# A change to a kernel

A Trainium2 kernel in raw Bass. Each change is traced through the code before it is run; then its result is given, and at the end why.

## The inputs

From the reference program:

~~~python
kernel_name = 'mk_prb_d1_jaxref_r4_b30741'
_drawn_inputs = setup_inputs
def setup_inputs(seed: int=0):
    np.random.seed(seed)
    _w = jnp.asarray
    def _L0_attn_setup():
        import jax, jax.numpy as jnp
        import numpy as np
        import math
        D_MODEL = 256
        NUM_HEADS = 16
        def alibi_slopes(num_heads):
            x = (2 ** 8) ** (1.0 / num_heads)
            return jnp.array([1.0 / x ** (i + 1) for i in range(num_heads)], dtype=jnp.float32)
        key = jax.random.key(seed)
        k1, k2 = jax.random.split(key)
        x = jax.random.normal(k1, (4, 512, D_MODEL), dtype=jnp.float32)
        W_kqv = jax.random.normal(k2, (3 * D_MODEL, D_MODEL), dtype=jnp.float32) * (1.0 / math.sqrt(D_MODEL))
        return {'x': x, 'W_kqv': W_kqv}
    _L0_attn_in = _L0_attn_setup()
    def _L0_ffn_setup():
        import jax, jax.numpy as jnp
        import numpy as np
        B, S, D = (1, 512, 256)
        E, K, F = (8, 2, 352)
        NS = 2
        SCALE = 2.5
        def _swiglu_mlp(x, wg, wu, wd):
            return jax.nn.silu(x @ wg) * (x @ wu) @ wd
        key = jax.random.key(seed)
        ks = jax.random.split(key, 8)
        s = 0.02
        return {'hidden_states': jax.random.normal(ks[0], (B, S, D), jnp.float32), 'gate_w': jax.random.normal(ks[1], (E, D), jnp.float32) * s, 'w_gate': jax.random.normal(ks[2], (E, D, F), jnp.float32) * s, 'w_up': jax.random.normal(ks[3], (E, D, F), jnp.float32) * s, 'w_down': jax.random.normal(ks[4], (E, F, D), jnp.float32) * s, 'sw_gate': jax.random.normal(ks[5], (D, F * NS), jnp.float32) * s, 'sw_up': jax.random.normal(ks[6], (D, F * NS), jnp.float32) * s, 'sw_down': jax.random.normal(ks[7], (F * NS, D), jnp.float32) * s}
    _L0_ffn_in = _L0_ffn_setup()
    _d = {'L0_attn_x': _L0_attn_in['x'], 'L0_attn_W_kqv': _L0_attn_in['W_kqv'], 'L0_ffn_gate_w': _L0_ffn_in['gate_w'], 'L0_ffn_w_gate': _L0_ffn_in['w_gate'], 'L0_ffn_w_up': _L0_ffn_in['w_up'], 'L0_ffn_w_down': _L0_ffn_in['w_down'], 'L0_ffn_sw_gate': _L0_ffn_in['sw_gate'], 'L0_ffn_sw_up': _L0_ffn_in['sw_up'], 'L0_ffn_sw_down': _L0_ffn_in['sw_down']}
    _x0 = _d['L0_attn_x']
    _d['L0_attn_x'] = jax.random.normal(jax.random.fold_in(jax.random.key(seed), 1), (8, 1024, 256), dtype=_x0.dtype)
    del _x0
    return _d
def setup_inputs(seed=0):
    import zlib
    import numpy as np
    out = dict(_drawn_inputs(seed))
    spreads = {}
    factors = {}
    for name, (base, spread) in spreads.items():
        noise = np.random.default_rng([zlib.crc32(name.encode()), seed]).standard_normal(out[name].shape)
        drawn = base * np.exp(spread * noise) if base else spread * noise
        out[name] = jnp.asarray(drawn.astype(out[name].dtype))
    for name, factor in factors.items():
        out[name] = (out[name] * factor).astype(out[name].dtype)
    return out
~~~

## The kernel

This version passes the check below. Parts that the changes do not touch are left out, as marked.

~~~python
from contextlib import ExitStack
import numpy as np
import concourse.bass as bass
from concourse import mybir
F32 = mybir.dt.float32
F32R = mybir.dt.float32r
I32 = mybir.dt.int32
ALU = mybir.AluOpType
ACT = mybir.ActivationFunctionType
AX = mybir.AxisListType
ds = bass.ds
P = 128
B, S, D = 8, 1024, 256
T = B * S
H, HD = 16, 16
E, F = 8, 352
NS = 2
EA = E + NS
KD = D // P
FC = [128, 128, 96]
NBLK = T // P
TT = 512
TB = TT // P
NT = T // TT
MOE_TILES = 2 * T // P + E
EPS = 1e-5
ROUTE_SCALE = 2.5
GU = 2 * F
DN = len(FC) * D
GROUPS = B * H // 4
GH = 4
HQ = S // 2
NK = S // P
VW = 32
S1_ROWS = 3 * HD + 2
S2_ROWS = 3 * HD + 3
def hold(eng, sem, value, passed):
    eng.wait_ge(sem, value).then_inc(passed, 1)
class Chain:
    def __init__(self, eng, sem, base=0, passed=None):
        self.eng, self.sem, self.base, self.passed, self.k = eng, sem, base, passed, 0
    def link(self, ins):
        ins.then_inc(self.sem, 1)
        self.k += 1
        if self.passed is None:
            self.eng.wait_ge(self.sem, self.base + self.k)
        else:
            hold(self.eng, self.sem, self.base + self.k, self.passed)
def steps(eng, n, unroll, emit, apart=1, lead=1):
    turns = (n - lead - apart) // unroll
    for j in range(lead):
        emit(j, j % unroll, j // unroll, j == 0, False)
    with eng.Fori(0, turns) as i:
        for u in range(lead, lead + unroll):
            emit(i * unroll + u, u % unroll, i + u // unroll, False, False)
    for j in range(lead + turns * unroll, n):
        emit(j, j % unroll, j // unroll, False, j == n - 1)
def build(nc, x, wqkv, gate_wt, w_gate, w_up, w_down, sw_gate, sw_up, sw_down, ident_in, tri_in, ali, out):
    with ExitStack() as kernel_ctx:
        def dram(name, shape, dt=F32):
            return nc.dram_tensor(name, shape, dt, kind="Internal").ap()
# ... lines 62 to 71 left out
        def sb(name, shape, dt=F32):
            return kernel_ctx.enter_context(nc.sbuf_tensor(name, shape, dt))
# ... lines 74 to 82 left out
        with ExitStack() as early_ctx:
            def sb(name, shape, dt=F32):
                return early_ctx.enter_context(nc.sbuf_tensor(name, shape, dt))
# ... lines 86 to 95 left out
def expert_parts(staging, gu, dn, n_all, e):
    gu32, dn32 = staging
    wg = [w[:].rearrange("p (k e f) -> p k e f", k=KD, e=n_all)[:, :, e] for w in gu]
    return [(gu32[:], *wg)] + [(dn32[0:r, c0:c1], *(w[0:r, e * DN + c0:e * DN + c1] for w in dn))
                               for r, c0, c1 in ((P, 0, 2 * D), (FC[2], 2 * D, 3 * D))]
def load_expert(eng, staging, g, u, d, landed):
    gu32, dn32 = staging
    eng.dma_start(gu32[:, :, 0:F], g.rearrange("(k p) f -> p k f", p=P)).then_inc(landed, 16)
    eng.dma_start(gu32[:, :, F:2 * F], u.rearrange("(k p) f -> p k f", p=P)).then_inc(landed, 16)
    eng.dma_start(dn32[:, 0:2 * D].rearrange("p (c d) -> p c d", c=2),
                  d[0:2 * P].rearrange("(c p) d -> p c d", p=P)).then_inc(landed, 16)
    eng.dma_start(dn32[0:FC[2], 2 * D:3 * D], d[2 * P:F]).then_inc(landed, 16)
def stage(nc, ctx, keep):
    def sb(name, shape, dt=F32):
        return ctx.enter_context(nc.sbuf_tensor(name, shape, dt))
    def ps(name, shape, dt=F32):
        return ctx.enter_context(nc.psum_tensor(name, shape, dt))
    def sem(name):
        return keep["ctx"].enter_context(nc.semaphore(name))
    return sb, ps, sem
def project(nc, keep, scratch, x, wqkv, gate_wt, sw_gate, sw_up, sw_down, ident_in, tri_in, ali):
    with ExitStack() as ctx:
# ... lines 118 to 177 left out
        def _(pool):
# ... lines 179 to 182 left out
            def load(n, u):
                pool.dma_start(x_sb[u][:], at(xr, n)).then_inc(s[f"x_in{u}"], 16)
            def store(n, u):
                hold(pool, s["xn_ready"], n + 1, s["passed"])
                pool.dma_start(at(xnr, n), xn[u][:]).then_inc(s[f"xn_st{u}"], 16)
# ... lines 188 to 193 left out
            g.iota(em8[:], [[1, E]], base=-E, channel_multiplier=0,
                   allow_small_or_imprecise_dtypes=True).then_inc(s["iota_done"], 1)
            g.iota(region[:], [[T, E]], base=0, channel_multiplier=0,
                   allow_small_or_imprecise_dtypes=True).then_inc(s["iota_done"], 1)
            g.iota(keep["token"][:], [[P, NBLK]], base=0, channel_multiplier=1).then_inc(s["iota_done"], 1)
            g.memset(zeros, 0).then_inc(s["pool_pro"], 1)
# ... lines 200 to 202 left out
            def power(n):
                hold(pool, s["ve_ready"], n + 1, s["passed"])
                g.tensor_tensor(root[:], ve[:], half[:], ALU.pow).then_inc(s["pow_ready"], 1)
# ... lines 206 to 209 left out
            def tile(n, u, turn, first, last):
                if not (isinstance(n, int) and n + 2 >= NT):
                    power(n + 2)
                    store(n + 2, u)
                    if not (isinstance(n, int) and n + 4 >= NT):
                        load(n + 4, u)
# ... lines 216 to 222 left out
        def _(dve):
            v = nc.vector
            pro = Chain(dve, s["dve_pro"])
            LN_LINKS = 6
            def moments(n, u, turn):
                c = Chain(dve, s["dve_ln"], n * LN_LINKS, s["passed"])
                dve.wait_ge(s[f"x_in{u}"], 16 * (turn + 1))
                for b in range(TB):
                    last = v.bn_stats(stats[:, b], x_sb[u][:, b])
                c.link(last)
                for b in range(TB):
                    last = v.bn_aggr(mv[:, b], stats[:, b])
                c.link(last)
                v.tensor_scalar(ve[:], mv[:, :, 1], EPS, None, ALU.add).then_inc(s["ve_ready"], 1)
                return c
# ... lines 238 to 254 left out
            def split_x(n, u):
                dve.wait_ge(s["xt_hi_ok"], n + 1)
                v.tensor_tensor(xt_lo[u][:], p_xt[:], xt_hi[u][:].bitcast(F32), ALU.subtract).then_inc(s["xt_lo_ok"], 1)
# ... lines 258 to 283 left out
            def pick_top(src, k):
                c.link(v.tensor_reduce(top[:], src, AX.X, ALU.max))
                c.link(v.tensor_tensor(cmp_a[:], src, wide(top), ALU.is_equal))
                c.link(v.tensor_tensor(cmp_b[:], cmp_a[:], em, ALU.mult))
                c.link(v.tensor_reduce(pick[:, k], cmp_b[:], AX.X, ALU.min))
                c.link(v.tensor_tensor(chosen[:, k], em, wide(pick[:, k]), ALU.is_equal))
# ... lines 290 to 310 left out
            def split_x(n, u):
                act.wait_ge(s["xt_ps"], n + 1)
                a.copy(xt_hi[u][:], p_xt[:]).then_inc(s["xt_hi_ok"], 1)
# ... lines 314 to 335 left out
        def _(pe):
            t = nc.tensor
            pe.wait_ge(s["const_in"], 32)
            def turn_x(n, u):
                pe.wait_ge(s["xn_ready"], n + 1)
                for b in range(TB):
                    for k in range(KD):
                        last = t.transpose(p_xt[:, k, b * P:(b + 1) * P], xn[u][:, b, k * P:(k + 1) * P], ident[:])
                last.then_inc(s["xt_ps"], 1)
            turn_x(0, 0)
            pe.wait_ge(s["dve_pro"], 2)
            def products(dst, lhs, rhs):
                n = 0
                for k in range(KD):
                    for a, b in ((0, 0), (0, 1), (1, 0)):
                        last = t.matmul(dst, lhs[a](k), rhs[b](k), start=(n == 0), stop=(n == 3 * KD - 1))
                        n += 1
                return last
# ... lines 354 to 372 left out
            chosen_by = both[:].rearrange("p e n -> p (e n)")
            t.matmul(p_qk[0][:], tri[:], chosen_by, start=True, stop=True)
            t.matmul(p_qk[1][:], ones[:], chosen_by, start=True, stop=True).then_inc(s["cnt_ps"], 1)
def experts(nc, keep, scratch, x, w_gate, w_up, w_down):
    with ExitStack() as ctx:
# ... lines 378 to 382 left out
        XB = 4
# ... lines 384 to 404 left out
        def stream(name, more):
            ns = (more + " x_in0 x_in1 x_in2 x_in3 xt_ps xt_hi xt_lo gate_ps up_ps gated h_ok "
                  "ht_ps ht_hi ht_lo y_ps y_free y_st0 y_st1 y_st2 y_st3")
            return {n: sem(f"{name}_{n}") for n in ns.split()}
        sh, rt = stream("sh", "r_in0 r_in1 r_in2 r_in3"), stream("rt", "id_in0 id_in1 id_in2 id_in3")
        def io(eng, q, n, src, dst, ids_of=None, residual=None):
            def load(j, u, free):
                if free is not None:
                    eng.wait_ge(q["xt_ps"], free)
                if ids_of is None:
                    eng.dma_start(x_sb[u][:], src[ds(j * P, P)]).then_inc(q[f"x_in{u}"], 16)
                else:
                    blk = eng.value_load(ids_of[0:1, ds(j, 1)], min_val=0, max_val=E * T // P - 1)
                    eng.dma_start(ids[u][:], src[ds(blk * P, P)]).then_inc(q[f"id_in{u}"], 16)
            for i in range(XB):
                eng.sem_inc(q[f"y_st{i}"], 16)
            for j in range(XB - 1):
                load(j, j, None)
            def load_residual(j, u, turn):
                eng.wait_ge(q[f"y_st{u}"], 16 * (turn + 1))
                eng.dma_start(y_sb[u][:], residual[ds(j * P, P)]).then_inc(q[f"r_in{u}"], 16)
            if residual is not None:
                load_residual(0, 0, 0)
                load_residual(1, 1, 0)
            def step(j, u, turn, first, last):
                if isinstance(j, int) and j > 4:
                    if j + XB - 1 < n:
                        load(j + XB - 1, (u + XB - 1) % XB, j)
                else:
                    load(j + XB - 1, (u + XB - 1) % XB, None if first else j)
                if not first:
                    store(j - 1, (u - 1) % XB)
                if residual is not None and not (isinstance(j, int) and j + 2 >= n):
                    load_residual(j + 2, (u + 2) % XB, turn + (u + 2) // XB)
            def store(j, u):
                eng.wait_ge(q["y_free"], j + 2)
                eng.dma_start(dst[ds(j * P, P)], y_sb[u][:]).then_inc(q[f"y_st{u}"], 16)
            steps(eng, n, XB, step, apart=XB - 1)
            store(n - 1, (n - 1) % XB)
            for i in range(XB):
                eng.wait_ge(q[f"y_st{i}"], 16 * (n // XB + 1))
        TILE_LINKS = 9
        def tables(c):
# ... lines 448 to 467 left out
        def _(pool):
            g = nc.gpsimd
            g.memset(one8[:], 1.0).then_inc(s["pool_pro"], 1)
            g.iota(tile_no[:], [[1, MOE_TILES]], base=0, channel_multiplier=0,
                   allow_small_or_imprecise_dtypes=True).then_inc(s["pool_pro"], 1)
            with pool.Fori(0, NT) as n:
                g.tensor_copy(slot_c[:], keep["slot_i"][:, :, ds(n * TB, TB)]).then_inc(s["copied"], 1)
                g.tensor_copy(token_c[:], keep["token"][:, ds(n * TB, TB)]).then_inc(s["copied"], 1)
# ... lines 476 to 494 left out
            def step(j, u, turn, first, last):
                hold(pool, rt[f"id_in{u}"], 16 * (turn + 1), s["passed"])
                g.indirect_dma_start(x_sb[u][:], None, scratch["xn"],
                                     bass.IndirectOffsetOnAxis(ids[u][:], 0)).then_inc(rt[f"x_in{u}"], 16)
            steps(pool, MOE_TILES, XB, step)
        def pe_stream(pe, q, n, subs, gu, dn, gu_off, dn_off):
            t = nc.tensor
            n_exp = NS if subs == NS else E
            def turn_x(j, u, turn):
                pe.wait_ge(q[f"x_in{u}"], 16 * (turn + 1))
                for k in range(KD):
                    last = t.transpose(p_x[:, k], x_sb[u][:, k * P:(k + 1) * P], ident[:])
                last.then_inc(q["xt_ps"], 1)
            def project_up(j, u, off, up):
                i = 0
                for k in range(KD):
                    for a, b in ((0, 0), (0, 1), (1, 0)):
                        ins = t.matmul((p_gate, p_up)[up][:, 0:F], xt[a][u % 2][:, k],
                                       gu[b][:, ds(off + (k * n_exp * GU + up * F), F)],
                                       start=(i == 0), stop=(i == 3 * KD - 1))
                        i += 1
                ins.then_inc(q["up_ps" if up else "gate_ps"], 1)
            def turn_h(job):
                pe.wait_ge(q["h_ok"], job + 1)
                for c, rows in enumerate(FC):
                    ins = t.transpose(p_h[0:rows, c], h_sb[:, c * P:c * P + rows], ident[:])
                ins.then_inc(q["ht_ps"], 1)
            def down(j, sub, par, off):
                pe.wait_ge(q["ht_lo"], subs * j + sub + 1)
                if sub == 0:
                    pe.wait_ge(q["y_free"], j + 1)
                i, all_ = 0, 3 * len(FC)
                for c, rows in enumerate(FC):
                    for a, b in ((0, 0), (0, 1), (1, 0)):
                        last = t.matmul(p_y[:, 0:D], ht[a][par][0:rows, c], dn[b][0:rows, ds(off + c * D, D)],
                                        start=(i == 0 and sub == 0), stop=(i == all_ - 1 and sub == subs - 1))
                        i += 1
                if sub == subs - 1:
                    last.then_inc(q["y_ps"], 1)
            def step(j, u, turn, first, last):
                if first:
                    turn_x(0, 0, 0)
                for sub in range(subs):
                    job = subs * j + sub
                    if not (isinstance(job, int) and job < 2):
                        jd = j - (2 // subs)
                        down(jd, sub, job_parity(subs, u % 2, sub), dn_off(pe, jd, sub))
                    off = gu_off(pe, j, sub)
                    if not (first and sub == 0):
                        turn_h(job - 1)
                    if sub == 0:
                        pe.wait_ge(q["xt_lo"], j + 1)
                    project_up(j, u, off, 0)
                    if sub == 0 and not last:
                        turn_x(j + 1, (u + 1) % XB, turn + (1 if u == XB - 1 else 0))
                    project_up(j, u, off, 1)
            steps(pe, n, XB, step, lead=2)
            jobs = subs * n
            for job in (jobs - 2, jobs - 1):
                if job == jobs - 1:
                    turn_h(job)
                j, sub = divmod(job, subs)
                down(j, sub, job % 2, dn_off(pe, j, sub))
        def job_parity(subs, par, sub):
            return par if subs == 1 else sub
        def act_stream(act, q, n, subs):
            a = nc.scalar
            def split_x(j, par):
                act.wait_ge(q["xt_ps"], j + 1)
                a.copy(xt[0][par][:], p_x[:]).then_inc(q["xt_hi"], 1)
            def step(j, u, turn, first, last):
                par = u % 2
                if first:
                    split_x(0, 0)
                for sub in range(subs):
                    job = subs * j + sub
                    act.wait_ge(q["gate_ps"], job + 1)
                    a.activation(gated[:], p_gate[:, 0:F], ACT.Silu).then_inc(q["gated"], 1)
                    if sub == 0 and not last:
                        split_x(j + 1, 1 - par)
                    act.wait_ge(q["ht_ps"], job + 1)
                    jp = job_parity(subs, par, sub)
                    a.copy(ht[0][jp][:, 0:2], p_h[:, 0:2])
                    a.copy(ht[0][jp][0:FC[2], 2], p_h[0:FC[2], 2]).then_inc(q["ht_hi"], 1)
            steps(act, n, XB, step)
        def dve_stream(dve, q, n, subs):
            v = nc.vector
            def split_x(j, par):
                dve.wait_ge(q["xt_hi"], j + 1)
                v.tensor_tensor(xt[1][par][:], p_x[:], xt[0][par][:].bitcast(F32), ALU.subtract).then_inc(q["xt_lo"], 1)
            def finish(j, u, turn):
                dve.wait_ge(q["y_ps"], j + 1)
                if subs == NS:
                    dve.wait_ge(q[f"r_in{u}"], 16 * (turn + 1))
                    v.tensor_tensor(y_sb[u][:], p_y[:, 0:D], y_sb[u][:], ALU.add).then_inc(q["y_free"], 1)
                else:
                    dve.wait_ge(q[f"y_st{u}"], 16 * (turn + 1))
                    v.tensor_copy(y_sb[u][:], p_y[:, 0:D]).then_inc(q["y_free"], 1)
            dve.sem_inc(q["y_free"], 1)
            def step(j, u, turn, first, last):
                par = u % 2
                if first:
                    split_x(0, 0)
                for sub in range(subs):
                    job = subs * j + sub
                    if sub == 0 and not last:
                        split_x(j + 1, 1 - par)
                    dve.wait_ge(q["gated"], job + 1)
                    dve.wait_ge(q["up_ps"], job + 1)
                    v.tensor_tensor(h_sb[:], p_up[:, 0:F], gated[:], ALU.mult).then_inc(q["h_ok"], 1)
                    if sub == 0 and not first:
                        finish(j - 1, (u - 1) % XB, turn - (1 if u == 0 else 0))
                    dve.wait_ge(q["ht_hi"], job + 1)
                    jp = job_parity(subs, par, sub)
                    v.tensor_tensor(ht[1][jp][:, 0:2], p_h[:, 0:2], ht[0][jp][:, 0:2].bitcast(F32), ALU.subtract)
                    v.tensor_tensor(ht[1][jp][0:FC[2], 2], p_h[0:FC[2], 2], ht[0][jp][0:FC[2], 2].bitcast(F32),
                                    ALU.subtract).then_inc(q["ht_lo"], 1)
                if last:
                    finish(j, u, turn)
            steps(dve, n, XB, step)
        @block.sync
        def _(sp):
            io(sp, sh, NBLK, scratch["xn"], scratch["base"], None, x)
            sp.wait_ge(s["tiles_ready"], 1)
            sp.wait_ge(s["scat"], 16 * 2 * NBLK)
            io(sp, rt, MOE_TILES, scratch["lists"], scratch["yr"], blk_i)
        @block.vector
        def _(dve):
            v = nc.vector
            c = Chain(dve, s["tab"])
            dve.wait_ge(s["pool_pro"], 2)
            c.link(v.tensor_scalar(nt_f[:], count[:], float(P - 1), None, ALU.add))
            c.link(v.tensor_copy(nt_i[:], nt_f[:]))
            c.link(v.tensor_scalar(nt_i[:], nt_i[:], 7, None, ALU.arith_shift_right))
            c.link(v.tensor_copy(nt_f[:], nt_i[:]))
            c.link(v.tensor_tensor_scan(end[:], one8[:], nt_f[:], 0.0, ALU.mult, ALU.add))
            c.link(v.tensor_tensor(base[:], end[:], nt_f[:], ALU.subtract))
            c.link(v.tensor_scalar(adj[:], em8[:], float(T // P), float(T // P * E), ALU.mult, ALU.add))
            c.link(v.tensor_tensor(adj[:], adj[:], base[:], ALU.subtract))
            c.link(v.tensor_scalar(back[:], adj[:], float(-P), None, ALU.mult))
            assert c.k == TILE_LINKS
            dve_stream(dve, sh, NBLK, NS)
            dve_stream(dve, rt, MOE_TILES, 1)
        @block.scalar
        def _(act):
            act_stream(act, sh, NBLK, NS)
            act_stream(act, rt, MOE_TILES, 1)
        @block.tensor
        def _(pe):
            pe_stream(pe, sh, NBLK, NS, keep["shared_gu"], keep["shared_dn"],
                      lambda pe, j, sub: sub * GU, lambda pe, j, sub: sub * DN)
            pe.wait_ge(s["split"], 6 * E)
            pe.wait_ge(s["tiles_ready"], 1)
            def offset(row, most):
                return lambda pe, j, sub: pe.value_load(w_off_i[0:1, row, ds(j, 1)], min_val=0, max_val=most)
            pe_stream(pe, rt, MOE_TILES, 1, wgu, wdn, offset(0, (E - 1) * GU), offset(1, (E - 1) * DN))
def attend(nc, keep, scratch, out):
    with ExitStack() as ctx:
        sb, ps, sem = stage(nc, ctx, keep)
        ident, logits, pick, slot, em8 = (keep[k] for k in ("ident", "logits", "pick", "slot", "em8"))
        NB_OP = 3
        PAIRS = GH // 2
        k_op = [sb(f"k_op{i}", [P, PAIRS, S], F32R) for i in range(NB_OP)]
        q_op = [sb(f"q_op{i}", [P, PAIRS, S], F32R) for i in range(NB_OP)]
        v_op = [sb(f"v_op{i}", [P, NK, GH * VW]) for i in range(NB_OP)]
        probs = [sb(f"probs{i}", [P, GH, HQ]) for i in range(4)]
        part = [sb(f"part{i}", [P, 2, 2, 4]) for i in range(2)]
        neg = [sb(f"neg{i}", [P, 8], F32R) for i in range(2)]
        m_row = [sb(f"m_row{i}", [8, P], F32R) for i in range(4)]
        o_sb = [sb(f"o_sb{i}", [P, HQ]) for i in range(2)]
        rec = sb("rec", [P, 4, GH])
        att = sb("att", [P, 2 * NK, D])
        base_c = [sb(f"base_c{i}", [P, D]) for i in range(2)]
        y_c = [[sb(f"y_c{k}{i}", [P, D]) for i in range(2)] for k in range(2)]
        fin = sb("fin", [P, 3, NK, D])
        slot_i = sb("yslot_i", [P, 2, NBLK], I32)
        col_i = [sb(f"col_i{i}", [P, 2], I32) for i in range(2)]
        col_w = [sb(f"col_w{i}", [P, 2]) for i in range(2)]
        wts = sb("wts", [P, 2, NBLK])
        ex, cmp_ = (fin[:, 0, 2 * i:2 * i + 2].rearrange("p q d -> p (q d)").rearrange("p (n e) -> p n e", e=E)
                    for i in range(2))
        t64, z64 = sb("t64", [P, NBLK]), sb("z64", [P, NBLK])
        p1 = [ps(f"p1_{i}", [P, 2, 512]) for i in range(2)]
        p2 = [ps(f"p2_{i}", [P, 512]) for i in range(3)]
        p_o = ps("p_o", [P, HQ])
        names = ("passed ones_in init s1_ps s1_read neg_ok s2_ps s2_read pv_done o_ok rec_ok sub_ok "
                 "ex_ok w_ready dve_w pool_c o_st0 o_st1 c_ok base_in0 base_in1 yg_in0 yg_in1 fin_base fin_y "
                 "dve_f fin_ok fin_st")
        s = {n: sem("t_" + n) for n in names.split()}
        k_in = [sem(f"t_k_in{u}") for u in range(NB_OP)]
        v_in = [sem(f"t_v_in{u}") for u in range(NB_OP)]
        m_in = [sem(f"t_m_in{c}") for c in range(4)]
        UNITS = 2 * NK * GH
        HALF = UNITS // 2
        MAX_UNITS = UNITS // 2
        CHUNK = 8
        CHUNKS = MAX_UNITS // CHUNK
        TURN_AT = {2 * CHUNK * c + 21: c for c in range(CHUNKS - 1)}
        OWN_TURN = 5
        OUT_COPY, OUT_TURN = 3, 13
        OUT_ENTRY = (OUT_TURN + 1) // 2
        SIDE = HQ // 2
        R1 = MAX_UNITS + 2
        R2 = UNITS + CHUNKS
        K_LOAD = 14
        def ring1(g, first):
            return MAX_UNITS if first else g * R1 + (MAX_UNITS - 1)
        def bank1(first, r):
            return ((MAX_UNITS if first else MAX_UNITS - 1) + r) % 2
        def ring2(g):
            return g * R2 + (CHUNKS - 1)
        def bank2(u, r):
            return (CHUNKS - 1 + (R2 % 3) * u + r) % 3
        def turn_entry(c):
            at = sorted([OWN_TURN, *TURN_AT])
            n = OWN_TURN if c == CHUNKS - 1 else [a for a in TURN_AT if TURN_AT[a] == c][0]
            return n + 1 + at.index(n)
        assert R1 % 2 == 0
        def groups(eng, emit):
            turns = (GROUPS - 2) // 3
            assert turns * 3 == GROUPS - 2
            emit(0, 0, 0, False, True)
            with eng.Fori(0, turns) as i:
                for r in range(3):
                    emit(i * 3 + (1 + r), (1 + r) % 3, i + (1 + r) // 3, True, True)
            emit(GROUPS - 1, (GROUPS - 1) % 3, (GROUPS - 1) // 3, True, False)
        def following(u, turn):
            return (u + 1) % 3, turn + (1 if u == 2 else 0)
        block = ctx.enter_context(nc.Block())
        @block.sync
        def _(sp):
            qk, ali = scratch["qk"], scratch["ali"]
            for i in range(NB_OP):
                sp.wait_ge(s["init"], NB_OP)
                for x in range(2):
                    row = 64 * x + S2_ROWS - 1
                    sp.dma_start(k_op[i][row:row + 1].bitcast(F32),
                                 ali[H:H + 1, 0:1].to_broadcast([1, PAIRS, S])).then_inc(s["ones_in"], 16)
            def load(g, u):
                b, hg = g // (H // GH), g % (H // GH)
                for base, op, parts in ((0, k_op, ((0, 0), (HD, 0), (2 * HD + 2, 1))),
                                        (D, q_op, ((0, 0), (HD, 1), (2 * HD + 2, 0)))):
                    for row, hl in parts:
                        src = (qk[hl][ds(hg * (GH * HD) + base, GH * HD), ds(b * S, S)]
                               .rearrange("(p x d) t -> x d p t", p=PAIRS, x=2))
                        for x in range(2):
                            r = 64 * x + row
                            sp.dma_start(op[u][r:r + HD].bitcast(F32), src[x]).then_inc(k_in[u], 16)
                al = ali[ds(hg * GH, GH)].rearrange("(p x) a t -> x a p t", x=2)
                for x in range(2):
                    r = 64 * x + 2 * HD
                    sp.dma_start(k_op[u][r:r + 2].bitcast(F32), al[x]).then_inc(k_in[u], 16)
                sp.dma_start(v_op[u][:], scratch["v"][ds(b * S, S), ds(hg * (GH * VW), GH * VW)]
                             .rearrange("(k p) c -> p k c", p=P)).then_inc(v_in[u], 16)
            def send_max(g, u, chunks, entry):
                for c in chunks:
                    half, pair = divmod(c, PAIRS)
                    sp.wait_ge(s["s2_read"], entry(c) + 4)
                    for x in range(2):
                        r = 64 * x + S2_ROWS - 1
                        sp.dma_start(q_op[u][r:r + 1, pair, half * HQ:(half + 1) * HQ]
                                     .rearrange("o (q c) -> o q c", q=4).bitcast(F32),
                                     m_row[c][4 * x:4 * x + 4].bitcast(F32)).then_inc(m_in[c], 16)
            load(0, 0)
            load(1, 1)
            send_max(0, 0, range(CHUNKS - 1), lambda c: c)
            def group(g, u, turn, has_prev, has_next):
                if has_next and not (isinstance(g, int) and g + 2 >= GROUPS):
                    if has_prev:
                        sp.wait_ge(s["pv_done"], g * (2 * NK) + NK)
                    load((g + 2) % GROUPS, (u + 2) % 3)
                entry = lambda c: ring2(g) + turn_entry(c)
                send_max(g, u, [CHUNKS - 1], entry)
                if has_next:
                    send_max(g + 1, following(u, turn)[0], range(CHUNKS - 1), entry)
            groups(sp, group)
            for i in range(NB_OP):
                n_loads = len([g for g in range(GROUPS + 1) if g % 3 == i])
                sp.wait_ge(k_in[i], n_loads * 16 * K_LOAD)
                sp.wait_ge(v_in[i], n_loads * 16)
            for half in range(2):
                sp.wait_ge(s["fin_ok"], half + 1)
                ring = (B - 1) % 2 * NK + 4 * half
                rows = ((B - 1) * NK + 4 * half) * P
                sp.dma_start(out[rows:rows + 4 * P].rearrange("(q p) d -> p q d", p=P),
                             att[:, ring:ring + 4]).then_inc(s["fin_st"], 16)
            sp.wait_ge(s["fin_st"], 32)
        @block.gpsimd
        def _(pool):
            g_ = nc.gpsimd
            for i in range(NB_OP):
                for x in range(2):
                    r = 64 * x + 32
                    g_.memset(q_op[i][r:r + 32].bitcast(F32), 1.0)
                pool.drain().then_inc(s["init"], 1)
            g_.tensor_copy(slot_i[:], slot[:]).then_inc(s["pool_c"], 1)
            pool.wait_ge(s["pool_c"], 1)
            pool.wait_ge(s["w_ready"], 1)
            for i in range(2):
                pool.dma_start(scratch["credit"][i], wts[:, 0, 0:1]).then_inc(s[f"o_st{i}"], 16)
            CPB = 7
            def combine(n, u, turn, ring):
                c = Chain(pool, s["pool_c"], n * CPB + 1, s["passed"])
                pool.dma_start(base_c[u][:], scratch["base"][ds(n * P, P)]).then_inc(s[f"base_in{u}"], 16)
                c.link(g_.tensor_copy(col_w[u][:], wts[:, :, ds(n, 1)].rearrange("p a o -> p (a o)")))
                c.link(g_.tensor_copy(col_i[u][:], slot_i[:, :, ds(n, 1)].rearrange("p a o -> p (a o)")))
                for k in range(2):
                    g_.indirect_dma_start(y_c[k][u][:], None, scratch["yr"],
                                          bass.IndirectOffsetOnAxis(col_i[u][:, k:k + 1], 0)).then_inc(s[f"yg_in{u}"], 16)
                hold(pool, s[f"base_in{u}"], 16 * (turn + 1), s["passed"])
                hold(pool, s[f"o_st{u}"], 16 * (turn + 1), s["passed"])
                acc = base_c[u]
                c.link(g_.tensor_tensor(acc[:], acc[:], att[:, ds(ring, 1)].rearrange("p o d -> p (o d)"), ALU.add))
                hold(pool, s[f"yg_in{u}"], 32 * (turn + 1), s["passed"])
                for k in range(2):
                    y = y_c[k][u]
                    c.link(g_.tensor_scalar(y[:], y[:], col_w[u][:, k:k + 1], None, ALU.mult))
                    c.link(g_.tensor_tensor(acc[:], acc[:], y[:], ALU.add))
                assert c.k == CPB
                pool.sem_inc(s["c_ok"], 1)
                pool.dma_start(out[ds(n * P, P)], acc[:]).then_inc(s[f"o_st{u}"], 16)
            GB = H // GH
            with pool.Fori(0, B - 1) as b:
                hold(pool, s["s1_read"], b * (GB * R1) + (ring1(GB, False) + OUT_ENTRY + 3), s["passed"])
                with pool.Fori(0, NK // 2) as i:
                    for u in range(2):
                        combine(b * NK + i * 2 + u, u, b * (NK // 2) + i, (b % 2) * NK + i * 2 + u)
            first = (B - 1) * NK
            pool.dma_start(fin[:, 0], scratch["base"][first * P:].rearrange("(q p) d -> p q d", p=P)).then_inc(s["fin_base"], 16)
            for q in range(NK):
                for k in range(2):
                    g_.indirect_dma_start(fin[:, 1 + k, q], None, scratch["yr"],
                                          bass.IndirectOffsetOnAxis(slot_i[:, k, first + q:first + q + 1], 0)
                                          ).then_inc(s["fin_y"], 16)
            for i in range(2):
                pool.wait_ge(s[f"o_st{i}"], 16 * ((B - 1) * NK // 2 + 1))
        @block.vector
        def _(dve):
            v = nc.vector
            c = Chain(dve, s["dve_w"])
            lg = logits[:].rearrange("p (n e) -> p n e", e=E)
            wide = lambda a: a[:, :, None].to_broadcast([P, NBLK, E])
            c.link(v.tensor_reduce(t64[:], lg, AX.X, ALU.max))
            v.tensor_tensor(ex[:], lg, wide(t64), ALU.subtract).then_inc(s["sub_ok"], 1)
            def weights():
                dve.wait_ge(s["ex_ok"], 1)
                c.link(v.tensor_reduce(z64[:], ex[:], AX.X, ALU.add))
                c.link(v.reciprocal(t64[:], z64[:]))
                c.link(v.tensor_tensor(ex[:], ex[:], wide(t64), ALU.mult))
                em = em8[:, None, :].to_broadcast([P, NBLK, E])
                for k in range(2):
                    c.link(v.tensor_tensor(cmp_[:], em, wide(pick[:, k]), ALU.is_equal))
                    c.link(v.tensor_tensor(cmp_[:], cmp_[:], ex[:], ALU.mult))
                    c.link(v.tensor_reduce(wts[:, k], cmp_[:], AX.X, ALU.add))
                c.link(v.tensor_tensor(t64[:], wts[:, 0], wts[:, 1], ALU.add))
                c.link(v.tensor_scalar(t64[:], t64[:], 1e-20, None, ALU.add))
                c.link(v.reciprocal(z64[:], t64[:]))
                for k in range(2):
                    ins = v.scalar_tensor_tensor(wts[:, k], wts[:, k], ROUTE_SCALE, z64[:], ALU.mult, ALU.mult)
                ins.then_inc(s["w_ready"], 1)
            dve.sem_inc(s["c_ok"], 2 * NK)
            dve.sem_inc(s["s1_read"], 2)
            def max_unit(use, bank, w):
                c_, r = divmod(w, CHUNK)
                qb, kh = divmod(r, 2)
                dve.wait_ge(s["s1_ps"], use + 1)
                v.tensor_reduce(part[c_ % 2][:, kh, :, qb], p1[bank][:], AX.X, ALU.max,
                                negate=True).then_inc(s["s1_read"], 1)
            def join(c_, done):
                dve.wait_ge(s["s1_read"], done)
                pt = part[c_ % 2]
                v.tensor_tensor(neg[c_ % 2][:], pt[:, 0].rearrange("p x q -> p (x q)"),
                                pt[:, 1].rearrange("p x q -> p (x q)"), ALU.min).then_inc(s["neg_ok"], 1)
            def output(g, half, use, bank):
                x_no = g * 2 + half
                b, hg = g // (H // GH), g % (H // GH)
                dve.wait_ge(s["s1_ps"], use + 1)
                ot = p1[bank][:, 0].rearrange("p (q h c) -> p q h c", q=4, h=GH)
                v.reciprocal(rec[:], ot[:, :, :, HD]).then_inc(s["rec_ok"], 1)
                dve.wait_ge(s["c_ok"], b * NK + NK)
                dve.wait_ge(s["rec_ok"], x_no + 1)
                dst = att[:, ds((b % 2) * NK + 4 * half, 4), ds(hg * (GH * HD), GH * HD)]
                v.tensor_tensor(dst.rearrange("p q (h c) -> p q h c", h=GH), ot[:, :, :, 0:HD],
                                rec[:, :, :, None].to_broadcast([P, 4, GH, HD]), ALU.mult).then_inc(s["s1_read"], 1)
            def last_terms():
                cf = Chain(dve, s["dve_f"])
                dve.wait_ge(s["fin_base"], 16)
                dve.wait_ge(s["fin_y"], 16 * 2 * NK)
                for k in range(2):
                    for q in range(NK):
                        n = (B - 1) * NK + q
                        ins = v.scalar_tensor_tensor(fin[:, 0, q], fin[:, 1 + k, q], wts[:, k, n:n + 1],
                                                     fin[:, 0, q], ALU.mult, ALU.add)
                    cf.link(ins)
            def final(half, done):
                ring = (B - 1) % 2 * NK + 4 * half
                acc = att[:, ring:ring + 4]
                dve.wait_ge(s["s1_read"], done)
                v.tensor_tensor(acc, acc, fin[:, 0, 4 * half:4 * half + 4], ALU.add).then_inc(s["fin_ok"], 1)
            for w in range(MAX_UNITS):
                max_unit(w, w % 2, w)
                if w % CHUNK == CHUNK - 1:
                    join(w // CHUNK, w + 3)
            weights()
            def group(g, u, turn, has_prev, has_next):
                base, r, w = ring1(g, not has_prev), 0, 0
                due = None
                for n in range(UNITS):
                    if has_next and n % 2:
                        max_unit(base + r, bank1(not has_prev, r), w)
                        r += 1
                        if due is not None:
                            join(*due)
                            due = None
                        if w % CHUNK == CHUNK - 1:
                            due = (w // CHUNK, base + (r + 2))
                        w += 1
                    if n % HALF == OUT_TURN and (n >= HALF or has_prev):
                        pg, ph = (g, 0) if n >= HALF else (g - 1, 1)
                        output(pg, ph, base + r, bank1(not has_prev, r))
                        r += 1
                        if not has_next and n >= HALF:
                            half0 = base + (r + 2)
                    if n == HALF - 1 and not has_next:
                        last_terms()
                if due is not None:
                    join(*due)
                if not has_next:
                    final(0, half0)
                    output(g, 1, base + r, bank1(not has_prev, r))
                    final(1, base + (r + 3))
            groups(dve, group)
        @block.scalar
        def _(act):
            a = nc.scalar
            act.wait_ge(s["sub_ok"], 1)
            a.activation(ex[:], ex[:], ACT.Exp).then_inc(s["ex_ok"], 1)
            act.sem_inc(s["s2_read"], 3)
            act.sem_inc(s["o_ok"], 1)
            act.sem_inc(s["pv_done"], NK)
            def row_copy(g, use, bank, c):
                act.wait_ge(s["s2_ps"], use + 1)
                if not (isinstance(g, int) and g == 0):
                    act.wait_ge(m_in[c], g * 32)
                a.copy(m_row[c][:], p2[bank][0:8, 0:P]).then_inc(s["s2_read"], 1)
            def output_copy(g, half):
                act.wait_ge(s["pv_done"], (g * 2 + half) * NK + 2 * NK)
                a.copy(o_sb[half][:], p_o[:]).then_inc(s["o_ok"], 1)
            for c in range(CHUNKS - 1):
                row_copy(0, c, c % 3, c)
            def group(g, u, turn, has_prev, has_next):
                base, r = ring2(g), 0
                for n in range(UNITS):
                    half, kb, h = n // HALF, n % HALF // GH, n % GH
                    act.wait_ge(s["s2_ps"], base + (r + 1))
                    if h == 0:
                        act.wait_ge(s["pv_done"], g * (2 * NK) + (half * NK + kb - 3 + NK))
                    a.activation(probs[kb % 4][:, h], p2[bank2(u, r)][:], ACT.Exp).then_inc(s["s2_read"], 1)
                    r += 1
                    if n == OWN_TURN:
                        row_copy(g, base + r, bank2(u, r), CHUNKS - 1)
                        r += 1
                    elif n in TURN_AT and has_next:
                        row_copy(g + 1, base + r, bank2(u, r), TURN_AT[n])
                        r += 1
                    if n % HALF == OUT_COPY and (n >= HALF or has_prev):
                        output_copy(*((g, 0) if n >= HALF else (g - 1, 1)))
                if not has_next:
                    output_copy(g, 1)
            groups(act, group)
        @block.tensor
        def _(pe):
            t = nc.tensor
            def max_half(u, bank, w, x):
                c, r = divmod(w, CHUNK)
                half, pair = divmod(c, PAIRS)
                qb, kh = divmod(r, 2)
                q0 = (4 * half + qb) * P
                lo = 64 * x
                return t.matmul(p1[bank][:, x], q_op[u][lo:lo + S1_ROWS, pair, q0:q0 + P],
                                k_op[u][lo:lo + S1_ROWS, pair, kh * 512:(kh + 1) * 512], start=True, stop=True)
            def turn_max(done, use, bank, c):
                pe.wait_ge(s["neg_ok"], done)
                pe.wait_ge(s["s2_read"], use + 1)
                t.transpose(p2[bank][0:8, 0:P], neg[c % 2][:].bitcast(F32), ident[:]).then_inc(s["s2_ps"], 1)
            def score(u, bank, n):
                half, kb, h = n // HALF, n % HALF // GH, n % GH
                pair, x = divmod(h, 2)
                lo = 64 * x
                t.matmul(p2[bank][:], k_op[u][lo:lo + S2_ROWS, pair, kb * P:(kb + 1) * P],
                         q_op[u][lo:lo + S2_ROWS, pair, half * HQ:(half + 1) * HQ],
                         start=True, stop=True).then_inc(s["s2_ps"], 1)
            def products(g, u, half, kb, side):
                if kb == 0 and side == 0:
                    pe.wait_ge(s["o_ok"], g * 2 + (half + 1))
                cols = slice(side * SIDE, (side + 1) * SIDE)
                for h in range(GH):
                    ins = t.matmul(p_o[32 * h:32 * h + 32, cols], v_op[u][:, kb, VW * h:VW * h + VW],
                                   probs[kb % 4][:, h, cols], start=(kb == 0 and side == 0), stop=(kb == NK - 1),
                                   skip_group_check=True)
                if side:
                    ins.then_inc(s["pv_done"], 1)
            def turn_output(g, half, use, bank):
                pe.wait_ge(s["o_ok"], g * 2 + (half + 2))
                pe.wait_ge(s["s1_read"], use + 1)
                for q in range(4):
                    ins = t.transpose(p1[bank][:, 0, q * P:(q + 1) * P], o_sb[half][:, q * P:(q + 1) * P], ident[:])
                ins.then_inc(s["s1_ps"], 1)
# ... lines 1003 to 1059 left out
def kernel(L0_attn_x, L0_attn_W_kqv, L0_ffn_gate_w, L0_ffn_w_gate, L0_ffn_w_up, L0_ffn_w_down,
           L0_ffn_sw_gate, L0_ffn_sw_up, L0_ffn_sw_down):
    import concourse.bacc as bacc
    from concourse.bass_utils import run_bass_kernel_spmd
    f32 = np.float32
# ... lines 1065 to 1085 left out
    args = [nc.dram_tensor(f"in_{k}", a.shape, mybir.dt.from_np(a.dtype), kind="ExternalInput").ap()
            for k, a in arrays.items()]
    out = nc.dram_tensor("out_0", (T, D), F32, kind="ExternalOutput").ap()
# ... lines 1089 to 1092 left out
~~~

## The check

Each version is built for the chip and then run in the instruction-level simulator with its race detector on. The run must end, and the outputs must be finite and agree with the reference within bounds. A version can fail by a data race, a semaphore race, a deadlock, NaN or inf, wrong values, a read of memory that it has not written, or a refusal by the build. The simulator fills memory that was never written with NaN and refuses most reads of bytes that still belong to an earlier tile. The race detector takes semaphore waits and drains, with what follows from them, as order. Queue order serves between TensorE's matmuls and transposes, except in the row-tile case below; on another engine it does not order a compute instruction's write after an earlier compute instruction's read, whatever the distance. It also counts as data races, when nothing orders them, two engines on one PSUM bank and 32-partition quadrant, reads included; two matmuls from different row tiles of one tiling mode into one bank and quadrant; and two Pool instructions in which different Q7 cores both read or both write the same 16 partitions, the cores being counted from each operand's start partition. A wait on an engine's compute instruction covers its earlier compute instructions. Most reads of SBUF or PSUM bytes last written under another tensor's name are refused, padding included.

## Change 1, to the kernel above

~~~diff
--- before.py
+++ after.py
@@ -714,9 +714,8 @@
             turns = (GROUPS - 2) // 3
             assert turns * 3 == GROUPS - 2
             emit(0, 0, 0, False, True)
-            with eng.Fori(0, turns) as i:
-                for r in range(3):
-                    emit(i * 3 + (1 + r), (1 + r) % 3, i + (1 + r) // 3, True, True)
+            for g in range(1, GROUPS - 1):
+                emit(g, g % 3, g // 3, True, True)
             emit(GROUPS - 1, (GROUPS - 1) % 3, (GROUPS - 1) // 3, True, False)
         def following(u, turn):
             return (u + 1) % 3, turn + (1 if u == 2 else 0)
~~~

### Trace

1. One hunk, in `groups` of `attend`. The runtime loop `eng.Fori(0, turns)` with three emits is replaced by a Python `for g in range(1, GROUPS - 1)` calling `emit(g, g % 3, g // 3, True, True)`. It serves every engine that calls `groups`: sync, vector and scalar on printed lines, and tensor in omitted lines. It touches operand rings `k_op/q_op/v_op`, semaphores `k_in`, `v_in`, `m_in`, `pv_done`, `s1_*` and `s2_*`, and every index computed from g. No buffer or shape changes.

2. Do the arguments agree? GROUPS = 8·16//4 = 32, so turns = 10 and the assert 30 = 30 holds. Old: g = 3i+1+r, u = (1+r)%3, turn = i+(1+r)//3.
   - i=0: g=1 gives (1,0), g=2 gives (2,0), g=3 gives (0,1).
   - Middle, i=5, r=0: g=16, u=1, turn=5; new 16%3=1, 16//3=5.
   - Last, i=9, r=2: g=30, u=0, turn=10; new 0, 10.

   Values are equal, and the number of groups stays 30. What differs is the type: g is now an int, so every `isinstance(g, int)` test can take the other branch.

3. Scalar engine: `if not (isinstance(g, int) and g == 0)` in `row_copy`. Inside the middle groups the calls pass g ≥ 1 or g+1 ≥ 2. The condition skips nothing new, so `act.wait_ge(m_in[c], g * 32)` is still emitted each time. No wait is lost here.

4. Vector engine: `group` tests only `has_prev` and `has_next`. `output` computes `b, hg` from ints: at g=16, half 0, b=4, hg=0, ring (b%2)·8 = 0, and wait c_ok ≥ 40. For g=1 with the previous half, pg=0 and b=0. These are the same numbers as the register form gave. `ds` with an int start is already used by the g=0 and g=31 emits.

5. Sync engine: `if has_next and not (isinstance(g, int) and g + 2 >= GROUPS)`. For g=1 the test is 3 ≥ 32, false, so it waits pv_done ≥ 24 and loads group 3 into slot 0. For g=15: load 17 into slot 2. For g=29: 31 ≥ 32 is false, so load 31 goes into slot 1. For g=30: 32 ≥ 32 is true and g is an int, so the branch is skipped. In the passing kernel g was a loop value at 30, hence `load((g + 2) % GROUPS, (u + 2) % 3)` ran as load(0, 2), a surplus load into slot 2. Does any compute need it? Group 31 uses slot 1, whose load was issued at g=29, and group 30 uses slot 0 from g=28. No operand data is missing.

6. Does anything count that surplus load? The end of the sync block has `n_loads = len([g for g in range(GROUPS + 1) if g % 3 == i])` and `sp.wait_ge(k_in[i], n_loads * 16 * K_LOAD)`. range(33) gives 11 for each of i=0,1,2. One load issues 2·3·2 = 12 operand-row DMAs plus 2 slope DMAs = 14 = K_LOAD, each adding 16, so 224 per load.
   - Slot 0: loads 0,3,…,30 = 11, value 2464, wait 2464: met.
   - Slot 1: loads 1,4,…,31 = 11, value 2464: met.
   - Slot 2: loads 2,5,…,29 = 10, value 2240, wait 2464: not met.

   `v_in[2]` likewise reaches 160 against 176.

7. Could another increment fill the gap? The printed increments of `k_in` and `v_in` occur only in `load`; `ones_in` and `m_in` are separate semaphores. The `load` calls are load(0,0), load(1,1) and the one in `group`. The tensor block (partly omitted, lines 1003 to 1059) would only be expected to wait on these, and the old total 33·224 already matched the three waits exactly from sync alone. So sync stops for ever at `k_in[2]` ≥ 2464.

8. What is behind that wait? The two final `out` DMAs that store the last eight blocks from `att`, and `sp.wait_ge(s["fin_st"], 32)`. The block cannot end. Printed vector, scalar and pool work does not need anything sync issues after this point, so the other engines can run out and only sync hangs.

9. Other places: pool does not call `groups`; its wait on `s1_read` counts increments, whose number and order are unchanged. The removed loop carried no explicit wait in printed code. Unrolling enlarges the instruction streams, about thirtyfold for these groups; no printed limit refuses that. No ordering between engines was weakened: the skipped branch at g=30 takes one `pv_done` wait (504) with its load, and the load was the only thing that wait protected, since later `send_max` calls wait on `s2_read` themselves.

10. Weighing: the only fault found is certain on every schedule. The surplus load vanishes at g=30 while the drain still expects 33 loads, so slot 2 falls 224 short. No earlier race or wrong value shows in the printed lines. The forecast is a hang of the sync engine near the end of `attend`.

Verdict before the run: it deadlocks (chance of passing: 3 in 100).

### Result

The version deadlocked.

~~~text
DeadlockException: Deadlock detected!
simulate(): machine quiescent with 5 timeline(s) still parked — deadlock:
  The program has branches, so an instruction said to be still to come may never run.
  Core 0: SP is stuck at I-4629 (EventSemaphore, just before kernel.py:778): t_k_in2 (Sem221) is 2240 and must be >= 2464. Everything found on this core that adds to it has run; SP I-4538 (DMACopy, kernel.py:745) is the last in program order.
  Core 0: PL is stuck at I-26000 (EventSemaphore): barrier_Pool_Activation_PE_DVE_SP_gather (Sem96) is 3 and must be >= 4. SP I-25997 (Drain, just after kernel.py:778) would add 1, but comes 4 instructions after I-4629, where SP is stuck.
  Core 0: ACT is stuck at I-25992 (EventSemaphore, just after kernel.py:941): barrier_Pool_Activation_PE_DVE_SP_release (Sem97) is 0 and must be >= 1. PL I-26001 (EventSemaphore) would add 4, but comes 1 instruction after I-26000, where PL is stuck.
  Core 0: DVE is stuck at I-25996 (EventSemaphore, just after kernel.py:892): barrier_Pool_Activation_PE_DVE_SP_release (Sem97) is 0 and must be >= 1. PL I-26001 (EventSemaphore) would add 4, but comes 1 instruction after I-26000, where PL is stuck.
  Core 0: PE is stuck at I-25994 (EventSemaphore, just after kernel.py:1000): barrier_Pool_Activation_PE_DVE_SP_release (Sem97) is 0 and must be >= 1. PL I-26001 (EventSemaphore) would add 4, but comes 1 instruction after I-26000, where PL is stuck.
~~~

## Trying a fix

Steps 5 and 6 found this fault: `t_k_in2` stands at 2240, ten loads, while SP needs 2464, eleven. The drain must count only issued loads, so `range(GROUPS)` gives 11, 11 and 10. Restoring the surplus load would only fetch operands that no group reads.

~~~diff
--- before.py
+++ after.py
@@ -769,5 +769,5 @@
             groups(sp, group)
             for i in range(NB_OP):
-                n_loads = len([g for g in range(GROUPS + 1) if g % 3 == i])
+                n_loads = len([g for g in range(GROUPS) if g % 3 == i])
                 sp.wait_ge(k_in[i], n_loads * 16 * K_LOAD)
                 sp.wait_ge(v_in[i], n_loads * 16)
~~~

The waits become 2464, 2464 and 2240 on `k_in`, and 176, 176 and 160 on `v_in`, exactly the totals issued. SP then waits for `fin_ok`, stores both halves and reaches the block's end, where the other four engines already stand. No buffer or other wait changes. The remaining risk is a race or wrong value that the deadlock kept from being reported; the skipped `pv_done` wait guarded only the absent load, so that risk looks small. Chance of passing: 94 in 100.

The patched version passed the check.

The pass confirms that the recounted drain is enough for SP to end, and no race or wrong value appeared behind the deadlock; the patched version was not run on a chip. The patch cures the fault: both waits on each slot now ask for just what `load` issues. The Python loop stays whole, and only the surplus load and its `pv_done` wait are given up. The printed lines show no other place to mend.

## Why change 1 failed

The rule comes from the code: a wait must ask for no more than the increments that are issued. Before the change, the loop value of `g` made `isinstance(g, int)` false, so the surplus load ran and matched the drain's count.

By the code a chip would hang too; not run there. The Trainium skill's hang-debugging page lists an unsatisfiable semaphore wait as a usual cause.

The trace in hindsight. The trace's forecast was right. Step 6 decided it, after step 5 found the load skipped.

Step 9, "one `pv_done` wait (504)": the value is 30 · 16 + 8 = 488. Step 9, "about thirtyfold for these groups": the loop body already held three groups, so 3 become 30, tenfold. Step 8, "only sync hangs": five timelines are parked, the other four in the closing barrier, though their work before it had ended.

Step 7 partly guessed about the omitted tensor lines; the message settles that everything found adding to `t_k_in2` had run. The pass of the patched version settles step 9's doubt about larger instruction streams for this check.

To carry over. When a runtime loop is unrolled in Python, evaluate every `isinstance(g, int)` guard at each trip where its outcome can change, and recount the increments still issued against every wait that counts them, in the loop or after it.
